# Graph layer, then causal attention over product-key table rows, per head

A Trainium2 kernel in raw Bass, and a series of changes to it. Each change is traced through the code, then its result is given.

For each of 16 batches, `gnn` normalises `x`, aggregates messages through `adj` and leaves the transposed, normalised result in `x2nT`; each of the 8 heads of a batch is then one `step`. Inside a step the PE combines gathered table rows with diagonal weights, and for each of four 128-row tiles runs `key_transpose`, `scores`, `prob_transpose`, `values` and `project`, while `front`, `rank` and `choose` prepare the next head. The scalar engine moves most PSUM results to SBUF and takes the exponentials, the Vector engine does the top-16 selection, the softmax minimum and the accumulation into `acc`, the GPSIMD queue gathers rows, and the sync queue loads inputs and stores `fin`. Cross-engine order rests on semaphores counted by batch, step and tile. Order among Vector instructions rests on `chain`, which `link` raises, `after` awaits and `restart` clears, with the expected value kept in the Python number `count[0]`.

## The inputs

The reference program's inputs, by name, type and shape:

~~~text
x: float32 [16, 512, 128]
adj: int32 [16, 512, 512]
L0_gnn_W_msg: float32 [128, 128]
L0_gnn_W_upd: float32 [128, 128]
L0_gnn_bias: float32 [128]
L0_ffn_Wq_pk: float32 [128, 1024]
L0_ffn_pk_keys: float32 [2, 128, 8, 64]
L0_ffn_Wq: float32 [128, 1024]
L0_ffn_keys_table: float32 [131072, 128]
L0_ffn_values_table: float32 [131072, 128]
L0_ffn_Wo: float32 [1024, 128]
~~~

## The kernel

This version passes the check below.

~~~python
from concourse import bass, mybir
from concourse.alu_op_type import AluOpType as ALU
F32 = mybir.dt.float32
U32 = mybir.dt.uint32
I32 = mybir.dt.int32
ACT = mybir.ActivationFunctionType
AX = mybir.AxisListType
P = 128
B, N, D = 16, 512, 128
T = N // P
H = 8
SIDES, NKEYS, DKEY = 2, 128, 64
TOPK = 16
ROWS = NKEYS * NKEYS
STEPS = B * H
RUN = [TOPK // (i + 1) for i in range(TOPK)]
START = [sum(RUN[:i]) for i in range(TOPK)]
NCAND = sum(RUN)
GROUPS = []
for _i in range(TOPK):
    if GROUPS and RUN[GROUPS[-1][0]] == RUN[_i]:
        GROUPS[-1][1] += 1
    else:
        GROUPS.append([_i, 1])
LOWEST = -3.4e38
EPS = 1e-5
SCALE = float(D) ** -0.5
def program(nc, x, adj, w_msg, w_upd, bias, wqpk_t, keys_t, wq, table, wo, out):
    def sb(name, shape, dt=F32):
        return nc.alloc_sbuf_tensor(name, shape, dt)
    def pb(name):
        return nc.alloc_psum_tensor(name, [P, 512], F32)
    sem = nc.alloc_semaphore
    w_hu = sb("w_hu", [P, 2 * D])
    bias_all = sb("bias_all", [P, D])
    wqpk_sb = sb("wqpk_sb", [DKEY, SIDES * H * D])
    keys_sb = sb("keys_sb", [DKEY, SIDES * H * NKEYS])
    w_sim = sb("w_sim", [P, H * SIDES * NKEYS])
    wq_sb = sb("wq_sb", [P, H * D])
    wq_head = sb("wq_head", [P, D])
    wo_sb = sb("wo_sb", [P, H, D])
    ident = sb("ident", [P, P])
    mask = sb("mask", [P, N])
    iota_i = sb("iota_i", [P, NCAND], I32)
    iota_f = sb("iota_f", [P, NCAND])
    head_row = sb("head_row", [P, H])
    x_in = sb("x_in", [P, T, D])
    adj_i = sb("adj_i", [P, T, N], I32)
    adj_f = sb("adj_f", [P, T, N])
    stats = sb("stats", [P, T, 6])
    meanvar = sb("meanvar", [P, T, 2])
    var = sb("var", [P, T])
    sd = sb("sd", [P, T])
    rstd = sb("rstd", [P, T])
    rstd2 = sb("rstd2", [P, T])
    xn = sb("xn", [P, T, D])
    xnT = sb("xnT", [P, N])
    hu = sb("hu", [P, T, 2 * D + 1])
    deg = sb("deg", [P, T])
    degpos = sb("degpos", [P, T])
    upd = sb("upd", [P, T, D])
    x2 = sb("x2", [P, T, D])
    x2nT = sb("x2nT", [P, N])
    sim = sb("sim", [P, T, SIDES * NKEYS])
    sim_rest = sb("sim_rest", [P, 2 * SIDES, NKEYS])
    top_v = sb("top_v", [P, T, SIDES, TOPK])
    top_i = sb("top_i", [P, T, SIDES, TOPK], U32)
    top_f = sb("top_f", [P, T, SIDES, TOPK])
    cand = sb("cand", [P, T, NCAND])
    cand_rest = sb("cand_rest", [P, T, NCAND])
    cand_row = sb("cand_row", [P, T, NCAND])
    best = sb("best", [P, T, TOPK])
    place = sb("place", [P, T, TOPK], U32)
    onehot = sb("onehot", [P, T, TOPK, NCAND])
    gap = sb("gap", [P, T, TOPK])
    wexp = sb("wexp", [P, T, TOPK])
    wsum = sb("wsum", [P, T])
    rows = [sb(f"rows{i}", [P, T * TOPK], U32) for i in range(2)]
    wts = [sb(f"wts{i}", [P, T, TOPK]) for i in range(2)]
    qT = [sb(f"qT{i}", [P, N]) for i in range(2)]
    got = [sb(f"got{t}", [P, TOPK, 2 * D]) for t in range(T)]
    diag = [sb(f"diag{i}", [P, TOPK, P]) for i in range(2)]
    kv = sb("kv", [P, T, 2 * D])
    keyT = sb("keyT", [P, N])
    neg = sb("neg", [P, N])
    neg_max = sb("neg_max", [P, 1])
    prob = sb("prob", [P, N])
    prob_sum = sb("prob_sum", [P, 1])
    prob_inv = sb("prob_inv", [P, 1])
    probT = sb("probT", [P, N])
    headT = sb("headT", [P, P])
    acc = sb("acc", [P, T, D])
    fin = sb("fin", [P, T, D])
    front_ps = [pb("front_ps0"), pb("front_ps1")]
    comb_ps = [pb("comb_ps0"), pb("comb_ps1")]
    score_ps = pb("score_ps")
    probT_ps = pb("probT_ps")
    small_ps = pb("small_ps")
    const_ps = pb("const_ps")
    keyT_ps, headT_ps = (small_ps[:, i * P:(i + 1) * P] for i in range(2))
    proj_ps = probT_ps[:, 0:D]
    ident_ps = const_ps[:, 0:P]
    wts_loaded = sem("wts_loaded")
    x_loaded, adj_loaded, out_stored = sem("x_loaded"), sem("adj_loaded"), sem("out_stored")
    zeroed, consts = sem("zeroed"), sem("consts")
    setup_ps, setup_sb, setup_v = sem("setup_ps"), sem("setup_sb"), sem("setup_v")
    x_used, adj_cast = sem("x_used"), sem("adj_cast")
    var_ready, sd_ready = sem("var_ready"), sem("sd_ready")
    xn_ready, xnT_ready, xnT_copied = sem("xn_ready"), sem("xnT_ready"), sem("xnT_copied")
    hu_ready, hu_copied, msg_ready = sem("hu_ready"), sem("hu_copied"), sem("msg_ready")
    wq_ready, q_ready, q_copied = sem("wq_ready"), sem("q_ready"), sem("q_copied")
    sim_ready, sim_copied, sim_used = sem("sim_ready"), sem("sim_copied"), sem("sim_used")
    gap_ready, wexp_ready, rows_ready = sem("gap_ready"), sem("wexp_ready"), sem("rows_ready")
    gathered = [sem(f"gathered{t}") for t in range(T)]
    diag_ready, combined, kv_copied = sem("diag_ready"), sem("combined"), sem("kv_copied")
    keyT_ready, keyT_copied = sem("keyT_ready"), sem("keyT_copied")
    scored, neg_ready, prob_ready = sem("scored"), sem("neg_ready"), sem("prob_ready")
    probT_ready, probT_copied = sem("probT_ready"), sem("probT_copied")
    headT_ready, headT_copied = sem("headT_ready"), sem("headT_copied")
    projected, added, fin_ready = sem("projected"), sem("added"), sem("fin_ready")
    chain = sem("chain")
    held = sem("held")
    def schedule(eng, setup, gnn, front, step):
        setup()
        gnn(0)
        front(0, 0, 0)
        with eng.Fori(0, B - 1) as b:
            with eng.Fori(0, H // 2 - 1) as i:
                step(b, i * 2, 0)
                step(b, i * 2 + 1, 1)
            step(b, H - 2, 0, gnn_too=True)
            step(b, H - 1, 1, last_head=True)
        with eng.Fori(0, H // 2 - 1) as i:
            step(B - 1, i * 2, 0)
            step(B - 1, i * 2 + 1, 1)
        step(B - 1, H - 2, 0)
        step(B - 1, H - 1, 1, last_head=True, last=True)
    block_ctx = nc.Block()
    block = block_ctx.__enter__()
    @block.sync
    def _(sp):
        def load_x(b):
            sp.dma_start(x_in[:, :, :], x[b].rearrange("(t p) d -> p t d", p=P)).then_inc(x_loaded, 16)
        def load_adj(b):
            sp.dma_start(adj_i[:, :, :], adj[b].rearrange("(t p) j -> p t j", p=P)).then_inc(adj_loaded, 16)
        def store(b):
            sp.dma_start(out[b].rearrange("(t p) d -> p t d", p=P), fin[:, :, :]).then_inc(out_stored, 16)
        load_x(0)
        load_adj(0)
        sp.dma_start(w_hu[:, 0:D], w_msg).then_inc(wts_loaded, 16)
        sp.dma_start(w_hu[:, D:2 * D], w_upd).then_inc(wts_loaded, 16)
        sp.dma_start(bias_all[:, :], bias.partition_broadcast(P)).then_inc(wts_loaded, 16)
        sp.dma_start(wqpk_sb[:, :], wqpk_t).then_inc(wts_loaded, 16)
        sp.dma_start(keys_sb[:, :], keys_t).then_inc(wts_loaded, 16)
        sp.dma_start(wq_sb[:, :], wq).then_inc(wts_loaded, 16)
        sp.dma_start(wo_sb[:, :, :], wo.rearrange("(h d) n -> d h n", d=D)).then_inc(wts_loaded, 16)
        with sp.Fori(0, B - 1) as b:
            sp.wait_ge(x_used, b + 1)
            load_x(b + 1)
            sp.wait_ge(adj_cast, b + 1)
            load_adj(b + 1)
            sp.wait_ge(fin_ready, (b + 1) * T)
            store(b)
        sp.wait_ge(fin_ready, B * T)
        store(B - 1)
        sp.wait_ge(out_stored, B * 16)
    @block.gpsimd
    def _(pool):
        pool.memset(ident[:, :], 0.0).then_inc(zeroed, 1)
        pool.memset(mask[:, :], 0.0).then_inc(zeroed, 1)
        pool.iota(iota_i[:, :], pattern=[[1, NCAND]], base=0, channel_multiplier=0).then_inc(consts, 1)
        pool.wait_ge(zeroed, 2)
        pool.affine_select(out=ident[:, :], in_=ident[:, :], compare_op=ALU.not_equal, fill=1.0, base=0,
                           pattern=[[-1, P]], channel_multiplier=1).then_inc(consts, 1)
        pool.affine_select(out=mask[:, :], in_=mask[:, :], compare_op=ALU.is_ge, fill=LOWEST, base=N - P,
                           pattern=[[-1, N]], channel_multiplier=1).then_inc(consts, 1)
        def step(s, par, first=False):
            pool.wait_ge(rows_ready, s + 1)
            pool.sem_inc(held, 1)
            for t in range(T):
                if not first:
                    pool.wait_ge(combined, s * T + (t + 1 - T))
                    pool.sem_inc(held, 1)
                for k in range(TOPK):
                    pool.indirect_dma_start(
                        out=got[t][:, k, :], out_offset=None, in_=table,
                        in_offset=bass.IndirectOffsetOnAxis(ap=rows[par][:, t * TOPK + k:t * TOPK + k + 1], axis=0),
                    ).then_inc(gathered[t], 16)
        step(0, 0, first=True)
        with pool.Fori(0, (STEPS - 2) // 2) as i:
            step(i * 2 + 1, 1)
            step(i * 2 + 2, 0)
        step(STEPS - 1, 1)
    @block.tensor
    def _(pe):
        def setup():
            pe.wait_ge(wts_loaded, 7 * 16)
            pe.wait_ge(consts, 3)
            for g in range(SIDES * H // 4):
                if g >= 2:
                    pe.wait_ge(setup_sb, g - 1)
                for j in range(4):
                    c = (g * 4 + j) * P
                    last = pe.matmul(front_ps[g % 2][:, j * P:(j + 1) * P], wqpk_sb[:, c:c + P],
                                     keys_sb[:, c:c + P], start=True, stop=True)
                last.then_inc(setup_ps, 1)
            pe.wait_ge(setup_sb, SIDES * H // 4)
            pe.wait_ge(setup_v, 1)
        def transpose_xn(n):
            pe.wait_ge(xn_ready, n + 1)
            for t in range(T):
                last = pe.transpose(front_ps[0][:, t * P:(t + 1) * P], xn[:, t, :], ident[:, :])
            last.then_inc(xnT_ready, 1)
        def gnn(b):
            if not isinstance(b, int):
                pe.wait_ge(q_copied, b * H)
                pe.wait_ge(sim_copied, b * H * 2)
            transpose_xn(b * 2)
            for i in range(2):
                if i == 0:
                    pe.wait_ge(xnT_copied, b * 2 + 1)
                for t in (2 * i, 2 * i + 1):
                    last = pe.matmul(front_ps[1 - i][:, (t % 2) * 2 * D:(t % 2 + 1) * 2 * D],
                                     xnT[:, t * P:(t + 1) * P], w_hu[:, :], start=True, stop=True)
                last.then_inc(hu_ready, 1)
            pe.wait_ge(adj_cast, b + 1)
            for i in range(2):
                pe.wait_ge(hu_copied, b * 2 + 2)
                for t in (2 * i, 2 * i + 1):
                    for j in range(T):
                        last = pe.matmul(front_ps[1 - i][:, (t % 2) * 2 * D:(t % 2) * 2 * D + D + 1],
                                         adj_f[:, j, t * P:(t + 1) * P], hu[:, j, 0:D + 1],
                                         start=(j == 0), stop=(j == T - 1))
                last.then_inc(msg_ready, 1)
            transpose_xn(b * 2 + 1)
        def front(b, h, par, first_head=False):
            f = b * H + h
            if first_head:
                pe.wait_ge(xnT_copied, b * 2 + 2)
            for i in range(2):
                if i == 0:
                    pe.wait_ge(q_copied, f)
                else:
                    pe.wait_ge(sim_copied, f * 2)
                for t in (2 * i, 2 * i + 1):
                    last = pe.matmul(front_ps[i][:, (t % 2) * 256:(t % 2 + 1) * 256], x2nT[:, t * P:(t + 1) * P],
                                     w_sim[:, bass.ds(h * 256, 256)], start=True, stop=True)
                last.then_inc(sim_ready, 1)
            pe.wait_ge(wq_ready, f + 1)
            pe.wait_ge(sim_copied, f * 2 + 1)
            pe.matmul(front_ps[0][:, :], wq_head[:, :], x2nT[:, :], start=True, stop=True).then_inc(q_ready, 1)
        def step(b, h, par, gnn_too=False, last_head=False, last=False):
            s = b * H + h
            if last_head and not last:
                front(b + 1, 0, 1 - par, first_head=True)
            elif not last:
                front(b, h + 1, 1 - par)
            def combine(t, k0, k1):
                if k0 == 0:
                    pe.wait_ge(gathered[t], s * (TOPK * 16) + TOPK * 16)
                    pe.wait_ge(diag_ready, s * T + t + 1)
                for k in range(k0, k1):
                    last = pe.matmul(comb_ps[t % 2][:, 0:2 * D], diag[t % 2][:, k, :], got[t][:, k, :],
                                     start=(k == 0), stop=(k == TOPK - 1))
                if k1 == TOPK:
                    last.then_inc(combined, 1)
            def key_transpose(t):
                pe.wait_ge(kv_copied, s * T + t + 1)
                pe.transpose(keyT_ps, kv[:, t, 0:D], ident[:, :]).then_inc(keyT_ready, 1)
            def scores(t):
                if t == 0:
                    pe.wait_ge(q_copied, s + 1)
                pe.wait_ge(keyT_copied, s * T + t + 1)
                pe.matmul(score_ps[:, 0:(t + 1) * P], qT[par][:, t * P:(t + 1) * P], keyT[:, 0:(t + 1) * P],
                          start=True, stop=True).then_inc(scored, 1)
            def prob_transpose(t):
                pe.wait_ge(prob_ready, s * T + t + 1)
                pe.wait_ge(added, s * T + t)
                for j in range(t + 1):
                    last = pe.transpose(probT_ps[:, j * P:(j + 1) * P], prob[:, j * P:(j + 1) * P], ident[:, :])
                last.then_inc(probT_ready, 1)
            def values(t):
                pe.wait_ge(probT_copied, s * T + t + 1)
                for j in range(t + 1):
                    last = pe.matmul(headT_ps, kv[:, j, D:2 * D], probT[:, j * P:(j + 1) * P],
                                     start=(j == 0), stop=(j == t))
                last.then_inc(headT_ready, 1)
            def project(t):
                pe.wait_ge(headT_copied, s * T + t + 1)
                pe.matmul(proj_ps, headT[:, :], wo_sb[:, bass.ds(h, 1), :].rearrange("p a n -> p (a n)"),
                          start=True, stop=True).then_inc(projected, 1)
            stages = (key_transpose, scores, prob_transpose, values, project)
            cuts = (0, 3, 5, 10, 13, TOPK)
            combine(0, 0, TOPK)
            for t in range(1, T):
                for stage, k0, k1 in zip(stages, cuts, cuts[1:]):
                    combine(t, k0, k1)
                    stage(t - 1)
                if t == 2 and gnn_too:
                    gnn(b + 1)
            for stage in stages:
                stage(T - 1)
        def first_front(b, h, par):
            front(b, h, par, first_head=True)
        schedule(pe, setup, gnn, first_front, step)
    @block.scalar
    def _(act):
        def copy(dst, src, scale=1.0):
            return act.activation(dst, src, ACT.Copy, scale=scale)
        def setup():
            for g in range(SIDES * H // 4):
                act.wait_ge(setup_ps, g + 1)
                copy(w_sim[:, g * 512:(g + 1) * 512], front_ps[g % 2][:, :]).then_inc(setup_sb, 1)
        def root(n):
            act.wait_ge(var_ready, n + 1)
            act.activation(sd[:, :], var[:, :], ACT.Sqrt).then_inc(sd_ready, 1)
        def gnn(b):
            act.wait_ge(adj_loaded, b * 16 + 16)
            copy(adj_f[:, :, :], adj_i[:, :, :]).then_inc(adj_cast, 1)
            root(b * 2)
            act.wait_ge(xnT_ready, b * 2 + 1)
            copy(xnT[:, :], front_ps[0][:, :]).then_inc(xnT_copied, 1)
            for i in range(2):
                act.wait_ge(hu_ready, b * 2 + i + 1)
                ps = front_ps[1 - i][:, :].rearrange("p (t c) -> p t c", t=2)
                copy(hu[:, 2 * i:2 * i + 2, 0:D], ps[:, :, 0:D])
                copy(hu[:, 2 * i:2 * i + 2, D + 1:], ps[:, :, D:2 * D]).then_inc(hu_copied, 1)
            root(b * 2 + 1)
            act.wait_ge(xnT_ready, b * 2 + 2)
            copy(x2nT[:, :], front_ps[0][:, :]).then_inc(xnT_copied, 1)
        def front(b, h, par, first=False):
            f = b * H + h
            act.wait_ge(q_ready, f)
            act.sem_inc(held, 1)
            copy(wq_head[:, :], wq_sb[:, bass.ds(h * D, D)]).then_inc(wq_ready, 1)
            for i in range(2):
                act.wait_ge(sim_ready, f * 2 + i + 1)
                if not first:
                    act.wait_ge(sim_used, f * 2 + (i - 1))
                copy(sim[:, 2 * i:2 * i + 2, :], front_ps[i][:, :]).then_inc(sim_copied, 1)
            act.wait_ge(q_ready, f + 1)
            copy(qT[par][:, :], front_ps[0][:, :], scale=SCALE).then_inc(q_copied, 1)
        def weights(f):
            act.wait_ge(gap_ready, f + 1)
            act.activation(wexp[:, :, :], gap[:, :, :], ACT.Exp).then_inc(wexp_ready, 1)
        def first_front(b, h, par):
            front(b, h, par, first=True)
            weights(b * H + h)
        def step(b, h, par, gnn_too=False, last_head=False, last=False):
            s = b * H + h
            if last_head and not last:
                front(b + 1, 0, 1 - par)
            elif not last:
                front(b, h + 1, 1 - par)
            def take_kv(t):
                act.wait_ge(combined, s * T + t + 1)
                copy(kv[:, t, :], comb_ps[t % 2][:, 0:2 * D]).then_inc(kv_copied, 1)
            def take_keyT(t):
                act.wait_ge(keyT_ready, s * T + t + 1)
                copy(keyT[:, t * P:(t + 1) * P], keyT_ps).then_inc(keyT_copied, 1)
            def exponent(t):
                act.wait_ge(neg_ready, s * T + t + 1)
                act.activation(prob[:, 0:(t + 1) * P], neg[:, 0:(t + 1) * P], ACT.Exp, bias=neg_max[:, :],
                               scale=-1.0, accum_out=prob_sum[:, :]).then_inc(prob_ready, 1)
            def take_probT(t):
                act.wait_ge(probT_ready, s * T + t + 1)
                copy(probT[:, 0:(t + 1) * P], probT_ps[:, 0:(t + 1) * P]).then_inc(probT_copied, 1)
            def take_headT(t):
                act.wait_ge(headT_ready, s * T + t + 1)
                copy(headT[:, :], headT_ps).then_inc(headT_copied, 1)
            def attend(t):
                take_keyT(t)
                exponent(t)
                take_probT(t)
                take_headT(t)
            for t in range(T):
                if t:
                    attend(t - 1)
                take_kv(t)
                if t == 1 and not last:
                    weights(s + 1)
                if t == 2 and gnn_too:
                    gnn(b + 1)
            attend(T - 1)
        schedule(act, setup, gnn, first_front, step)
    @block.vector
    def _(dve):
        count = [0]
        def link(instruction):
            instruction.then_inc(chain, 1)
            count[0] += 1
            return count[0]
        def after(n):
            dve.wait_ge(chain, n)
        def restart():
            after(count[0])
            dve.sem_clear(chain)
            count[0] = 0
        def setup():
            dve.wait_ge(consts, 3)
            dve.tensor_copy(ident_ps, ident[:, :])
            dve.tensor_copy(iota_f[:, :], iota_i[:, :])
            for h in range(H):
                dve.memset(head_row[:, h:h + 1], float(h * ROWS))
            n = link(dve.memset(hu[:, :, D:D + 1], 1.0))
            after(n)
            dve.sem_inc(setup_v, 1)
            restart()
        def layernorm(src, n):
            for t in range(T):
                a = link(dve.bn_stats(stats[:, t, :], src[:, t, :]))
            for t in range(T):
                after(a - T + 1 + t)
                c = link(dve.bn_aggr(meanvar[:, t, :], stats[:, t, :]))
            after(c)
            dve.tensor_scalar(var[:, :], meanvar[:, :, 1], EPS, None, ALU.add).then_inc(var_ready, 1)
            dve.wait_ge(sd_ready, n + 1)
            after(link(dve.reciprocal(rstd[:, :], sd[:, :])))
            after(link(dve.tensor_tensor(rstd2[:, :], rstd[:, :], rstd[:, :], ALU.mult)))
            after(link(dve.tensor_tensor(rstd2[:, :], rstd2[:, :], var[:, :], ALU.mult)))
            after(link(dve.tensor_scalar(rstd2[:, :], rstd2[:, :], -0.5, 1.5, ALU.mult, ALU.add)))
            after(link(dve.tensor_tensor(rstd[:, :], rstd[:, :], rstd2[:, :], ALU.mult)))
            for t in range(T):
                a = link(dve.tensor_scalar(xn[:, t, :], src[:, t, :], meanvar[:, t, 0:1], rstd[:, t:t + 1],
                                           ALU.subtract, ALU.mult))
            after(a)
            dve.sem_inc(xn_ready, 1)
        def gnn(b):
            restart()
            dve.wait_ge(x_loaded, b * 16 + 16)
            dve.sem_inc(held, 1)
            layernorm(x_in, b * 2)
            for i in range(2):
                dve.wait_ge(msg_ready, b * 2 + i + 1)
                ps = front_ps[1 - i][:, :].rearrange("p (t c) -> p t c", t=2)
                d, g = deg[:, 2 * i:2 * i + 2], degpos[:, 2 * i:2 * i + 2]
                a = link(dve.tensor_scalar(d, ps[:, :, D], 1.0, None, ALU.max))
                c = link(dve.tensor_scalar(g, ps[:, :, D], 0.0, None, ALU.is_gt))
                after(a)
                after(link(dve.reciprocal(d, d)))
                after(link(dve.tensor_tensor(d, d, g, ALU.mult)))
                for t in (2 * i, 2 * i + 1):
                    a = link(dve.scalar_tensor_tensor(upd[:, t, :], ps[:, t % 2, 0:D], deg[:, t:t + 1],
                                                      hu[:, t, D + 1:], ALU.mult, ALU.add))
            after(a)
            after(link(dve.tensor_tensor(upd[:, :, :], upd[:, :, :],
                                         bias_all[:, :].unsqueeze(1).broadcast_to([P, T, D]), ALU.add)))
            after(link(dve.scalar_tensor_tensor(x2[:, :, :], upd[:, :, :], 0.0, x_in[:, :, :], ALU.max, ALU.add)))
            dve.sem_inc(x_used, 1)
            if isinstance(b, int):
                link(dve.tensor_copy(acc[:, :, :], x2[:, :, :]))
            layernorm(x2, b * 2 + 1)
        def rank(f, i):
            dve.wait_ge(sim_copied, f * 2 + i + 1)
            dve.sem_inc(held, 1)
            lanes = [(2 * i + u, p, 2 * u + p) for u in range(2) for p in range(SIDES)]
            full = [sim[:, t, p * NKEYS:(p + 1) * NKEYS] for t, p, _ in lanes]
            rest = [sim_rest[:, r, :] for _, _, r in lanes]
            for n in range(5):
                for (t, p, r), src, left in zip(lanes, full, rest):
                    v, ix = top_v[:, t, p, :], top_i[:, t, p, :]
                    if n:
                        after(count[0] - len(lanes) + 1)
                    if n == 0:
                        link(dve.max(v[:, 0:8], src))
                    if n == 1:
                        link(dve.max_index(ix[:, 0:8], v[:, 0:8], src))
                    if n == 2:
                        link(dve.match_replace(left, v[:, 0:8], src, LOWEST))
                    if n == 3:
                        link(dve.max(v[:, 8:16], left))
                    if n == 4:
                        link(dve.max_index(ix[:, 8:16], v[:, 8:16], left))
            after(count[0])
            dve.sem_inc(sim_used, 1)
        def choose(f, h, par):
            a = link(dve.tensor_copy(top_f[:, :, 0, :], top_i[:, :, 0, :]))
            c = link(dve.tensor_scalar(top_f[:, :, 1, :], top_i[:, :, 1, :], float(NKEYS),
                                       head_row[:, bass.ds(h, 1)], ALU.mult, ALU.add))
            for dst, src in ((cand, top_v), (cand_row, top_f)):
                for i, n in GROUPS:
                    w = RUN[i]
                    if src is top_f:
                        after(c)
                    o = dst[:, :, START[i]:START[i] + n * w].rearrange("p t (a w) -> p t a w", a=n)
                    link(dve.tensor_tensor(o, src[:, :, 0, i:i + n].unsqueeze(3).broadcast_to([P, T, n, w]),
                                           src[:, :, 1, 0:w].unsqueeze(2).broadcast_to([P, T, n, w]), ALU.add))
            after(count[0])
            for n in range(5):
                for t in range(T):
                    if n:
                        after(count[0] - T + 1)
                    v, ix = best[:, t, :], place[:, t, :]
                    if n == 0:
                        link(dve.max(v[:, 0:8], cand[:, t, :]))
                    if n == 1:
                        link(dve.max_index(ix[:, 0:8], v[:, 0:8], cand[:, t, :]))
                    if n == 2:
                        link(dve.match_replace(cand_rest[:, t, :], v[:, 0:8], cand[:, t, :], LOWEST))
                    if n == 3:
                        link(dve.max(v[:, 8:16], cand_rest[:, t, :]))
                    if n == 4:
                        link(dve.max_index(ix[:, 8:16], v[:, 8:16], cand_rest[:, t, :]))
                if n == 3:
                    after(count[0])
                    dve.tensor_tensor(gap[:, :, :], best[:, :, :], best[:, :, 0:1].broadcast_to([P, T, TOPK]),
                                      ALU.subtract).then_inc(gap_ready, 1)
            after(count[0])
            flat = onehot[:, :, :, :].rearrange("p t k c -> p (t k) c")
            n = T * TOPK
            after(link(dve.tensor_tensor(
                flat, place[:, :, :].rearrange("p t k -> p (t k)").unsqueeze(2).broadcast_to([P, n, NCAND]),
                iota_f[:, :].unsqueeze(1).broadcast_to([P, n, NCAND]), ALU.is_equal)))
            after(link(dve.tensor_tensor(onehot[:, :, :, :], onehot[:, :, :, :],
                                         cand_row[:, :, :].unsqueeze(2).broadcast_to([P, T, TOPK, NCAND]), ALU.mult)))
            with nc.allow_low_precision(reason="the sum of one row number and zeros"):
                dve.tensor_reduce(rows[par][:, :], flat, AX.X, ALU.add).then_inc(rows_ready, 1)
            dve.wait_ge(wexp_ready, f + 1)
            after(link(dve.tensor_reduce(wsum[:, :], wexp[:, :, :], AX.X, ALU.add)))
            after(link(dve.reciprocal(wsum[:, :], wsum[:, :])))
            after(link(dve.tensor_tensor(wts[par][:, :, :], wexp[:, :, :],
                                         wsum[:, :].unsqueeze(2).broadcast_to([P, T, TOPK]), ALU.mult)))
        def first_front(b, h, par):
            rank(b * H + h, 0)
            rank(b * H + h, 1)
            choose(b * H + h, h, par)
            restart()
        def step(b, h, par, gnn_too=False, last_head=False, last=False):
            s = b * H + h
            def weigh(t):
                if t >= 2:
                    dve.wait_ge(combined, s * T + t - 1)
                dve.tensor_tensor(diag[t % 2][:, :, :], ident_ps.unsqueeze(1).broadcast_to([P, TOPK, P]),
                                  wts[par][:, t, :].unsqueeze(2).broadcast_to([P, TOPK, P]),
                                  ALU.mult).then_inc(diag_ready, 1)
            def negate(t):
                dve.wait_ge(scored, s * T + t + 1)
                dve.sem_inc(held, 1)
                n = (t + 1) * P
                dve.tensor_tensor_reduce(out=neg[:, 0:n], in0=score_ps[:, 0:n], in1=mask[:, N - n:N], scale=-1.0,
                                         scalar=-LOWEST, op0=ALU.add, op1=ALU.min,
                                         accum_out=neg_max[:, :]).then_inc(neg_ready, 1)
            def add(t):
                dve.wait_ge(prob_ready, s * T + t + 1)
                a = link(dve.reciprocal(prob_inv[:, :], prob_sum[:, :]))
                dve.wait_ge(projected, s * T + t + 1)
                after(a)
                if last_head:
                    if t == 0:
                        dve.wait_ge(out_stored, b * 16)
                    a = link(dve.scalar_tensor_tensor(fin[:, t, :], proj_ps, prob_inv[:, :], acc[:, t, :],
                                                      ALU.mult, ALU.add))
                    after(a)
                    dve.sem_inc(fin_ready, 1)
                    dve.sem_inc(added, 1)
                    if not last:
                        link(dve.tensor_copy(acc[:, t, :], x2[:, t, :]))
                else:
                    a = link(dve.scalar_tensor_tensor(acc[:, t, :], proj_ps, prob_inv[:, :], acc[:, t, :],
                                                      ALU.mult, ALU.add))
                    after(a)
                    dve.sem_inc(added, 1)
            weigh(0)
            weigh(1)
            if not last:
                rank(s + 1, 0)
            negate(0)
            add(0)
            weigh(2)
            if not last:
                rank(s + 1, 1)
                choose(s + 1, 0 if last_head else h + 1, 1 - par)
            negate(1)
            add(1)
            if gnn_too:
                gnn(b + 1)
            weigh(3)
            negate(2)
            add(2)
            negate(3)
            add(3)
            restart()
        schedule(dve, setup, gnn, first_front, step)
    block_ctx.__exit__(None, None, None)
def kernel(x, adj, L0_gnn_W_msg, L0_gnn_W_upd, L0_gnn_bias, L0_ffn_Wq_pk, L0_ffn_pk_keys, L0_ffn_Wq,
           L0_ffn_keys_table, L0_ffn_values_table, L0_ffn_Wo):
    import numpy as np
    import concourse.bacc as bacc
    from concourse.bass_utils import run_bass_kernel_spmd as run
    c = np.ascontiguousarray
    wqpk = np.asarray(L0_ffn_Wq_pk).reshape(D, SIDES, H, DKEY)
    keys = np.asarray(L0_ffn_pk_keys)
    arrays = {
        "x": c(x), "adj": c(adj), "w_msg": c(L0_gnn_W_msg), "w_upd": c(L0_gnn_W_upd), "bias": c(L0_gnn_bias),
        "wqpk_t": c(wqpk.transpose(3, 2, 1, 0).reshape(DKEY, H * SIDES * D)),
        "keys_t": c(keys.transpose(3, 2, 0, 1).reshape(DKEY, H * SIDES * NKEYS)),
        "wq": c(L0_ffn_Wq),
        "table": c(np.concatenate([np.asarray(L0_ffn_keys_table), np.asarray(L0_ffn_values_table)], axis=1)),
        "wo": c(L0_ffn_Wo),
    }
    nc = bacc.Bacc("TRN2", target_bir_lowering=False, num_devices=1)
    args = [nc.dram_tensor(f"in_{n}", a.shape, mybir.dt.from_np(a.dtype), kind="ExternalInput").ap()
            for n, a in arrays.items()]
    out = nc.dram_tensor("out", (B, N, D), F32, kind="ExternalOutput").ap()
    program(nc, *args, out)
    r = run(nc, [{f"in_{n}": a for n, a in arrays.items()}], core_ids=[0])
    return np.asarray(r.results[0]["out"])
~~~

## The check

Each version is built for the chip and then run in the instruction-level simulator with its race detector on. The run must end, and the outputs must be finite and agree with the reference within bounds. A version can fail by a data race (a PSUM bank conflict among them), a semaphore race, a deadlock, NaN or inf, wrong values, a read of memory that it has not written, or a refusal by the build. The simulator fills memory that was never written with NaN and refuses most reads of bytes that still belong to an earlier tile.

## Change 1, to the kernel above

~~~diff
--- before.py
+++ after.py
@@ -97,8 +97,7 @@
     probT_ps = pb("probT_ps")
     small_ps = pb("small_ps")
     const_ps = pb("const_ps")
-    keyT_ps, headT_ps = (small_ps[:, i * P:(i + 1) * P] for i in range(2))
-    proj_ps = probT_ps[:, 0:D]
+    keyT_ps, headT_ps, proj_ps = (small_ps[:, i * P:(i + 1) * P] for i in range(3))
     ident_ps = const_ps[:, 0:P]
     wts_loaded = sem("wts_loaded")
     x_loaded, adj_loaded, out_stored = sem("x_loaded"), sem("adj_loaded"), sem("out_stored")
@@ -275,7 +274,6 @@
                           start=True, stop=True).then_inc(scored, 1)
             def prob_transpose(t):
                 pe.wait_ge(prob_ready, s * T + t + 1)
-                pe.wait_ge(added, s * T + t)
                 for j in range(t + 1):
                     last = pe.transpose(probT_ps[:, j * P:(j + 1) * P], prob[:, j * P:(j + 1) * P], ident[:, :])
                 last.then_inc(probT_ready, 1)
@@ -287,6 +285,7 @@
                 last.then_inc(headT_ready, 1)
             def project(t):
                 pe.wait_ge(headT_copied, s * T + t + 1)
+                pe.wait_ge(added, s * T + t)
                 pe.matmul(proj_ps, headT[:, :], wo_sb[:, bass.ds(h, 1), :].rearrange("p a n -> p (a n)"),
                           start=True, stop=True).then_inc(projected, 1)
             stages = (key_transpose, scores, prob_transpose, values, project)
@@ -300,9 +299,7 @@
                     gnn(b + 1)
             for stage in stages:
                 stage(T - 1)
-        def first_front(b, h, par):
-            front(b, h, par, first_head=True)
-        schedule(pe, setup, gnn, first_front, step)
+        schedule(pe, setup, gnn, front, step)
     @block.scalar
     def _(act):
         def copy(dst, src, scale=1.0):
@@ -527,6 +524,7 @@
             restart()
         def step(b, h, par, gnn_too=False, last_head=False, last=False):
             s = b * H + h
+            restart()
             def weigh(t):
                 if t >= 2:
                     dve.wait_ge(combined, s * T + t - 1)
@@ -579,7 +577,6 @@
             add(2)
             negate(3)
             add(3)
-            restart()
         schedule(dve, setup, gnn, first_front, step)
     block_ctx.__exit__(None, None, None)
 def kernel(x, adj, L0_gnn_W_msg, L0_gnn_W_upd, L0_gnn_bias, L0_ffn_Wq_pk, L0_ffn_pk_keys, L0_ffn_Wq,
~~~

The change moves `proj_ps` into `small_ps`, moves the `added` wait to `project`, passes `front` directly to the PE's `schedule`, and moves the Vector `restart()` to the head of `step`. Two things are to be checked: whether the PE's first `front` reads `x2nT` only after its copy, and whether each `restart()` awaits every outstanding link before clearing `chain` in every `Fori` iteration.

`schedule` on the PE now calls `front(0, 0, 0)` with `first_head=False`, so `pe.wait_ge(xnT_copied, b * 2 + 2)` is not issued. Just before, `gnn(0)` ends in `transpose_xn(1)`, which fills all 512 columns of `front_ps[0]` and raises `xnT_ready` to 2. The scalar engine then copies that bank into `x2nT`. The first wait of `front` is `pe.wait_ge(q_copied, f)` with f = 0, already met. Its matmuls write `front_ps[0]` and read `x2nT` with nothing ordering them after the copy: PE write and scalar read share one bank, and `x2nT` may still be unwritten.

The first step of the inner body in the outer loop is traced with `count[0]` at 0, so its head `restart()` is `after(0)`. Between inner trips this is harmless, since `add(3)` awaits link 89. At the outer wrap, the `last_head` step leaves link 93, `dve.tensor_copy(acc[:, t, :], x2[:, t, :])`, unawaited, and the clear races with it. In `small_ps`, `key_transpose(3)` also lacks order against the read in `add(2)`. Both further faults lie inside `step`, behind `front(0, 0, 0)`, so the bank conflict on `front_ps[0]` comes first.

Verdict: it fails with a data race.

Result: the version failed with a data race.

~~~text
PsumBankConflict: PSUM bank conflict (core 0): Activation READ(front_ps0) and the earlier PE WRITE(front_ps0) both use PSUM bank 0, partitions 0-31, and nothing orders them: the earlier instruction is PE instruction #46 and engine Activation is only synchronized with PE instructions through #44. Two engines may not access one 2048-byte PSUM bank within the same 32-partition quadrant at the same time, reads included and whether or not their bytes overlap (here partitions 0-127 on PE and 0-127 on Activation): the bank is one single-ported RAM per partition and the hardware does not arbitrate. On trn2 the NEFF runs to completion and NRT reports TRAINIUM_NC_ERROR_TYPE_PSUM_COLLISION (NRT_EXEC_COMPLETED_WITH_ERR, code 1004), a colliding read can return corrupted data and a colliding Activation or DVE write is mostly dropped; measured for every pairing of a PE write, an Activation read or write and a DVE read or write in one block, clean across quadrants and across banks. Order the two with a semaphore wait, or put them on different banks. (neuron-cc's scheduler fences such pairs, in a pass concourse does not run; Tile serializes the accesses to each PSUM bank.)
[cut]
~~~

## Change 2, to the kernel above

This one passes the check and is taken as given; a later change starts from it.

~~~diff
--- before.py
+++ after.py
@@ -117,7 +117,8 @@
     scored, neg_ready, prob_ready = sem("scored"), sem("neg_ready"), sem("prob_ready")
     probT_ready, probT_copied = sem("probT_ready"), sem("probT_copied")
     headT_ready, headT_copied = sem("headT_ready"), sem("headT_copied")
-    projected, added, fin_ready = sem("projected"), sem("added"), sem("fin_ready")
+    projected, added = sem("projected"), sem("added")
+    fin_ready, fin_free = sem("fin_ready"), sem("fin_free")
     chain = sem("chain")
     held = sem("held")
     def schedule(eng, setup, gnn, front, step):
~~~

## Change 3, to the kernel above

~~~diff
--- before.py
+++ after.py
@@ -535,7 +535,6 @@
                                   ALU.mult).then_inc(diag_ready, 1)
             def negate(t):
                 dve.wait_ge(scored, s * T + t + 1)
-                dve.sem_inc(held, 1)
                 n = (t + 1) * P
                 dve.tensor_tensor_reduce(out=neg[:, 0:n], in0=score_ps[:, 0:n], in1=mask[:, N - n:N], scale=-1.0,
                                          scalar=-LOWEST, op0=ALU.add, op1=ALU.min,
~~~

The change removes the `dve.sem_inc(held, 1)` that stood in `negate` between the wait on `scored` and the `tensor_tensor_reduce`. Two things are to be checked: whether the wait on `scored` alone keeps every part of the `tensor_tensor_reduce` from reading `score_ps` before the scores are written, and whether no wait in the kernel depends on the count of `held`.

`scores(t)` on the PE writes `score_ps`, and its matmul raises `scored` once, so tile t of step s brings the count to s * T + t + 1. `dve.wait_ge(scored, s * T + t + 1)` now stands directly ahead of the `tensor_tensor_reduce` in the Vector engine's in-order queue. With `accum_out` that operation is two instructions: the Trainium skill, "VectorE: DVE Perf Modes", describes a main one and an accumulator read that has no inputs. Only the main one reads `score_ps`, and both stand behind the wait, so neither part touches the bank before the scores are there.

In the other direction, `scores(t + 1)` follows `prob_transpose(t)` on the PE, which awaits `prob_ready`. `exponent(t)` raises that only after `neg_ready`, which the reduce itself raises, so the bank is not rewritten under the read.

The remaining uses of `held` are `pool.sem_inc(held, 1)`, `act.sem_inc(held, 1)` and the `dve.sem_inc(held, 1)` lines in `gnn` and `rank`. Each is an increment, so four fewer per step change no condition any engine tests.

Verdict: it passes the check.

Result: the version passed the check.

## Change 4, on top of change 2

~~~diff
--- before.py
+++ after.py
@@ -155,6 +155,7 @@
         sp.dma_start(keys_sb[:, :], keys_t).then_inc(wts_loaded, 16)
         sp.dma_start(wq_sb[:, :], wq).then_inc(wts_loaded, 16)
         sp.dma_start(wo_sb[:, :, :], wo.rearrange("(h d) n -> d h n", d=D)).then_inc(wts_loaded, 16)
+        sp.sem_inc(fin_free, 1)
         with sp.Fori(0, B - 1) as b:
             sp.wait_ge(x_used, b + 1)
             load_x(b + 1)
@@ -162,6 +163,8 @@
             load_adj(b + 1)
             sp.wait_ge(fin_ready, (b + 1) * T)
             store(b)
+            sp.wait_ge(out_stored, (b + 1) * 16)
+            sp.sem_inc(fin_free, 1)
         sp.wait_ge(fin_ready, B * T)
         store(B - 1)
         sp.wait_ge(out_stored, B * 16)
@@ -276,7 +279,8 @@
                           start=True, stop=True).then_inc(scored, 1)
             def prob_transpose(t):
                 pe.wait_ge(prob_ready, s * T + t + 1)
-                pe.wait_ge(added, s * T + t)
+                if t:
+                    pe.wait_ge(added, s * T + t)
                 for j in range(t + 1):
                     last = pe.transpose(probT_ps[:, j * P:(j + 1) * P], prob[:, j * P:(j + 1) * P], ident[:, :])
                 last.then_inc(probT_ready, 1)
~~~

The change makes the sync engine increment `fin_free` at the start and after awaiting each looped store's `out_stored`, and skips `prob_transpose`'s `added` wait at `t == 0`. Two things are to be checked: whether `prob_ready` orders the previous step's last read of `proj_ps` before `prob_transpose(0)` overwrites `probT_ps`, and whether the sync engine's `out_stored` wait leaves every engine able to proceed.

`proj_ps` is `probT_ps[:, 0:D]`, so `prob_transpose(0)` of step s overwrites what `add(3)` of step s - 1 read. `add(3)` passes `after(a)` once its `scalar_tensor_tensor` has landed, and `negate(0)` of step s is issued behind that. `negate(0)` raises `neg_ready`, `exponent(0)` awaits it and raises `prob_ready` to s * T + 1, and `prob_transpose(0)` still awaits that count. The old read is therefore finished before the transpose writes. For t from 1 to 3 the `added` wait remains, and step 0 has no earlier read.

On the sync queue, iteration b issues `load_x(b + 1)` and `load_adj(b + 1)` before it waits on `fin_ready` and stores. These are the inputs `gnn(b + 1)` needs in head 6 of batch b. After `store(b)` the stores issued total (b + 1) * 16 on `out_stored`, exactly the new wait, and the transfer needs no further action from any engine. The Vector engine's `dve.wait_ge(out_stored, b * 16)` needs only stores up to b - 1, issued once batch b - 1 raised `fin_ready`. `fin_free` merely counts to 16, so every queue keeps moving.

Verdict: it passes the check.

Result: the version passed the check.

## Change 5, on top of change 3

~~~diff
--- before.py
+++ after.py
@@ -513,20 +513,20 @@
                 iota_f[:, :].unsqueeze(1).broadcast_to([P, n, NCAND]), ALU.is_equal)))
             after(link(dve.tensor_tensor(onehot[:, :, :, :], onehot[:, :, :, :],
                                          cand_row[:, :, :].unsqueeze(2).broadcast_to([P, T, TOPK, NCAND]), ALU.mult)))
-            with nc.allow_low_precision(reason="the sum of one row number and zeros"):
-                dve.tensor_reduce(rows[par][:, :], flat, AX.X, ALU.add).then_inc(rows_ready, 1)
+            dve.tensor_reduce(rows[par][:, :], flat, AX.X, ALU.add).then_inc(rows_ready, 1)
             dve.wait_ge(wexp_ready, f + 1)
             after(link(dve.tensor_reduce(wsum[:, :], wexp[:, :, :], AX.X, ALU.add)))
             after(link(dve.reciprocal(wsum[:, :], wsum[:, :])))
             after(link(dve.tensor_tensor(wts[par][:, :, :], wexp[:, :, :],
                                          wsum[:, :].unsqueeze(2).broadcast_to([P, T, TOPK]), ALU.mult)))
-        def first_front(b, h, par):
-            rank(b * H + h, 0)
-            rank(b * H + h, 1)
-            choose(b * H + h, h, par)
+        def first_front(f, par, h):
+            rank(f, 0)
+            rank(f, 1)
+            choose(f, par, h)
             restart()
-        def step(b, h, par, gnn_too=False, last_head=False, last=False):
-            s = b * H + h
+        def step(s, par, h, next_batch=None, last_head=False, last=False):
+            nh = 0 if last_head else h + 1
+            restart()
             def weigh(t):
                 if t >= 2:
                     dve.wait_ge(combined, s * T + t - 1)
~~~

The change drops the `allow_low_precision` context around the reduction into `rows`, rewrites the parameter lists of the Vector `first_front` and `step`, and adds a `restart()` at the head of `step`. Two things are to be checked: whether the arguments `schedule` passes and the names `step`'s body uses match the new signatures, and whether the build accepts the `tensor_reduce` into `rows` without that context.

`schedule` calls `front(0, 0, 0)`, and after it `step(b, i * 2, 0)` and `step(b, H - 2, 0, gnn_too=True)`. In `first_front(f, par, h)` all three arguments are 0, so `rank(f, 0)` and `choose(f, par, h)` bind to correct values. `step` does not match: `gnn_too=True` names a parameter replaced by `next_batch`, and the body still uses `gnn_too` and `b`, which its signature no longer supplies. That fault lies in `step`, which is traced only after `front` returns.

`rows` is declared `[P, T * TOPK], U32`, and the reduction into it adds 50 products per output with `ALU.add`. The other `tensor_reduce`, into the float32 `wsum`, stands in no context; this one stood in `nc.allow_low_precision`, the declaration that a sum may go to something other than float32. Without the declaration, the build's precision guard meets an undeclared integer accumulation while tracing `choose` inside `front(0, 0, 0)`.

The chip would not be harmed: each sum is one row number below H * ROWS = 131072 plus zeros, exact in fp32. The guard stops the build there, ahead of the mismatch in `step`.

Verdict: the build refuses it.

Result: the version was refused by the build.

~~~text
ValueError: Not accumulating in float32! This might be a precision bug. Fix or silence `with nc.allow_low_precision(reason=...):`
  line 582, in _: schedule(dve, setup, gnn, first_front, step)
  line 126, in schedule: front(0, 0, 0)
  line 525, in first_front: choose(f, par, h)
  line 516, in choose: dve.tensor_reduce(rows[par][:, :], flat, AX.X, ALU.add).then_inc(rows_ready, 1)
~~~
